# A change to a kernel

A Trainium2 kernel in raw Bass. Each change is traced through the code before it is run; then its result is given, and at the end why.

## The inputs

The reference program's inputs, by name, type and shape:

~~~text
x: float32 [16, 112, 256]
ctx_1024: float32 [16, 375, 256]
mask_Bx1xSxS2_if1: int32 [16, 1, 112, 375]
L0_attn_Wq: float32 [256, 256]
L0_attn_bq: float32 [256]
L0_attn_Wk: float32 [256, 256]
L0_attn_bk: float32 [256]
L0_attn_Wv: float32 [256, 256]
L0_attn_bv: float32 [256]
L0_attn_Wo: float32 [256, 256]
L0_xattn_Wq: float32 [256, 256]
L0_xattn_bq: float32 [256]
L0_xattn_Wk: float32 [256, 256]
L0_xattn_bk: float32 [256]
L0_xattn_Wv: float32 [256, 256]
L0_xattn_bv: float32 [256]
L0_xattn_Wo: float32 [256, 256]
L0_xattn_bo: float32 [256]
L0_ffn_gate_w: float32 [1024, 256]
L0_ffn_up_w: float32 [1024, 256]
L0_ffn_down_w: float32 [256, 1024]
L0_ffn_s_in: float32 [1]
L0_ffn_s_in_down: float32 [1]
~~~

## The kernel

This version passes the check below. Parts that the changes do not touch are left out, as marked.

~~~python
from contextlib import ExitStack
import concourse.bass as bass
from concourse import mybir
FP32, BF16, I32 = mybir.dt.float32, mybir.dt.bfloat16, mybir.dt.int32
RMAX = bass.bass_isa.ReduceOp.max
ALU, ACT, AX = mybir.AluOpType, mybir.ActivationFunctionType, mybir.AxisListType
B, TOK, D = 16, 112, 256
H, DH = 16, 16
KEYS = 375
NKC, KP = 3, 125
FF = 1024
P = 128
NE = D // P
HM = H // NE
NG, NJ = 4, 4
BLK = 16
NEG_SELF = -1.0e9
PEN = -(2.0 ** 100)
EPS = 1e-5
HALF = TOK // 2
SCALE = DH ** -0.5
EXP_BITS = 0x7F800000
FP4_MAX, FP8_MAX = 6.0, 448.0
class Count:
    def __init__(self):
        self.n, self.per_turn, self.turn = 0, 0, None
    def value(self):
        return self.n if self.turn is None else self.n + self.per_turn * self.turn
class Links(Count):
    def __init__(self, eng, sem):
        super().__init__()
        self.eng, self.sem = eng, sem
    def __call__(self, ins):
        self.n += 1
        ins.then_inc(self.sem, 1)
        self.eng.wait_ge(self.sem, self.value())
def wait(eng, sem, value):
# ... lines 38 to 45 stand in the diff
                return (c - s, (c - s) % 2, (c - s) // 2) if 0 <= c - s < B else None
            return 2 * i + (c - s), (c - s) % 2, i + (c - s) // 2
        return seq
    for t in range(first):
        before = [k.n for k in counts]
        step(at(None, t))
    start = [k.n for k in counts]
    for k, n in zip(counts, before):
        k.per_turn = 2 * (k.n - n)
    turns = (B - first) // 2
    with eng.Fori(0, turns) as i:
        for k in counts:
            k.turn = i
        step(at(i, first))
        step(at(i, first + 1))
    for k, n in zip(counts, start):
        assert k.n - n == k.per_turn
        k.turn, k.n = None, n + k.per_turn * turns
    for t in range(B, B + depth - 1):
        step(at(None, t))
def decoder_layer(nc, x, ctx_in, mask, a_wq, a_bq, a_wk, a_bk, a_wv, a_bv, a_wo,
                  c_wq, c_bq, c_wk, c_bk, c_wv, c_bv, c_wo, c_bo,
                  w_gate, w_up, w_down, s_in, s_in_down, out):
    with ExitStack() as stack:
        def sb(name, shape, dt=FP32):
            return stack.enter_context(nc.sbuf_tensor(name, shape, dt))
        def sem(name):
            return stack.enter_context(nc.semaphore(name))
        xs = sb("xs", [TOK, B, D])
        stats = sb("stats", [TOK, 2, 6])
        resid = sb("resid", [TOK, 2, D])
        mvt = sb("mvt", [TOK, 2, 2])
        mv = sb("mv", [TOK, B, 2])
# ... lines 79 to 81 left out
        identf = sb("identf", [P, P])
        identb = sb("identb", [P, P], BF16)
        own = sb("own", [P, HM])
        corners = sb("corners", [TOK, 4, TOK], BF16)
        raw = sb("raw", [P, 4, NE, D])
        wo_pad = sb("wo_pad", [P, NE, NG, NJ, 32])
        wqT, wkT, wvT = (sb(n, [P, NE, D]) for n in ("wqT", "wkT", "wvT"))
        wo = sb("wo", [P, NG, D])
        cq, ck, cv = (sb(n, [P, NE, D]) for n in ("cq", "ck", "cv"))
        cwo = sb("cwo", [P, NG, D])
        abq, abk, cbq, cbk = (sb(n, [P, NE]) for n in ("abq", "abk", "cbq", "cbk"))
        abv = sb("abv", [TOK, D])
# ... lines 94 to 96 left out
        xn = sb("xn", [TOK, 2, D])
        xnT = sb("xnT", [P, 2, NE, TOK])
# ... lines 99 to 102 left out
        ex = sb("ex", [P, 3, H, TOK])
        pT = sb("pT", [TOK, 2, H, TOK])
        oT = sb("oT", [P, 2, NG, TOK])
        negmax = sb("negmax", [P, 2, HALF], BF16)
        den = sb("den", [P, 3, TOK])
        rden = sb("rden", [P, 3, TOK])
# ... lines 109 to 113 left out
        scores = [stack.enter_context(nc.psum_tensor(f"scores{i}", [P, 2, 512], FP32)) for i in range(2)]
        head_out = stack.enter_context(nc.psum_tensor("head_out", [P, 512], FP32))
        small = stack.enter_context(nc.psum_tensor("small", [P, 512], FP32))
        wide = stack.enter_context(nc.psum_tensor("wide", [P, 2, 512], FP32))
        WB = 3 * 2 * FF // BLK // B
# ... lines 119 to 129 left out
        w_t = sb("w_t", [P, WB * BLK])
        w_e = sb("w_e", [P, WB * BLK])
        w_s = sb("w_s", [P, WB * BLK])
        r16 = sb("r16", [P, FF + D], BF16)
        def blocks(ap):
            return ap.rearrange("p (n s) -> p n s", s=BLK)
        def over_blocks(ap, rows, n):
            return ap.unsqueeze(2).to_broadcast([rows, n, BLK])
        def block_scales(dve, link, src, bufs, g0, g1):
            amax, sc, e, sc8, inv = bufs
            link(dve.tensor_reduce(amax, src, AX.X, ALU.max, apply_absolute_value=True))
            link(dve.scalar_tensor_tensor(out=sc, in0=amax, scalar=1.0 / FP4_MAX, in1=g0,
                                          op0=ALU.mult, op1=ALU.mult))
            link(dve.tensor_scalar(sc, sc, FP8_MAX, 0.0, ALU.min, ALU.max))
            link(dve.tensor_scalar(e.bitcast(I32), sc.bitcast(I32), EXP_BITS, None, ALU.bitwise_and))
            link(dve.tensor_scalar(e, e, 2.0 ** -6, 1.5 * 2.0 ** 20, ALU.max, ALU.mult))
            link(dve.tensor_tensor(amax, e, sc, ALU.add))
            link(dve.tensor_tensor(sc8, amax, e, ALU.subtract))
            link(dve.tensor_scalar(inv, sc8, 2.0 ** -9, None, ALU.max))
            link(dve.reciprocal(inv, inv))
            return dve.tensor_tensor(inv, inv, g1, ALU.mult)
# ... lines 151 to 163 left out
        with nc.Block() as block:
            @block.sync
            def _(sp):
                sp.dma_start(xs[:], x.rearrange("b t d -> t b d")).then_inc(ld_x, 16)
# ... lines 168 to 179 left out
                for dst, bias, rows in ((abv, a_bv, TOK), (cbv, c_bv, KP), (cbo, c_bo, TOK)):
                    sp.dma_start(dst[:], bias.unsqueeze(0).to_broadcast([rows, D])).then_inc(ld_c, 16)
                for n, s in enumerate((s_in, s_in_down)):
                    sp.dma_start(gs[:, n:n + 1], s.unsqueeze(0).to_broadcast([P, 1])).then_inc(ld_c, 16)
# ... lines 184 to 190 left out
            def _(pool):
                pool.memset(identf[:], 0.0).then_inc(pad0, 1)
# ... lines 193 to 201 left out
                pool.affine_select(out=own[:], in_=own[:], compare_op=ALU.is_ge, fill=0.0, base=0,
                                   pattern=[[-DH, HM]], channel_multiplier=1).then_inc(pool_link, 1)
# ... lines 204 to 207 left out
                pool.affine_select(out=own[:], in_=own[:], compare_op=ALU.is_ge, fill=0.0, base=DH - 1,
                                   pattern=[[DH, HM]], channel_multiplier=-1).then_inc(made, 1)
# ... lines 210 to 217 left out
            def _(pe):
# ... lines 219 to 228 left out
                for g in range(NG):
                    for a in range(NE):
                        o = ((g % 2) * NE + a) * P
                        last = pe.transpose(wide[:, g // 2, o:o + P], wo_pad[:, a, g].rearrange("p j d -> p (j d)"),
                                            identf[:])
# ... lines 234 to 236 left out
            def _(act):
                for n, dst in enumerate((wqT, wkT, wvT)):
                    act.wait_ge(w_ps, n + 1)
                    src = (scores[0][:, 0], scores[0][:, 1], scores[1][:, 0])[n]
                    act.copy(dst[:].rearrange("p a b -> p (a b)"), src[:, 0:NE * D]).then_inc(w_sb, 1)
                for n in range(2):
                    act.wait_ge(w_ps, 4 + n)
                    act.copy(wo[:, 2 * n:2 * n + 2].rearrange("p g f -> p (g f)"), wide[:, n, :]).then_inc(w_sb, 1)
            @block.vector
            def _(dve):
# ... lines 247 to 249 left out
                dve.memset(head_out[:], 0.0)
                dve.wait_ge(padded, 1)
                dve.wait_ge(ld_w, 64)
                dve.tensor_copy(wo_pad[:, :, :, :, 0:DH],
                                raw[:, 3].rearrange("p a (g j d) -> p a g j d", g=NG, j=NJ)).then_inc(padded, 1)
                dve.wait_ge(ld_x, 16)
                for b in range(B):
                    link(dve.bn_stats(stats[:, b % 2], xs[:, b, :]))
                    last = dve.bn_aggr(mv[:, b, :], stats[:, b % 2])
                link(last)
                dve.tensor_scalar(varp[:], mv[:, :, 1], EPS, None, ALU.add).then_inc(stats_done, 1)
                dve.wait_ge(ld_f, 48)
                for n in range(3):
                    dve.tensor_reduce(wmax[:, n:n + 1], raw_w[:, n], AX.X, ALU.max,
                                      apply_absolute_value=True).then_inc(w_max, 1)
                dve.wait_ge(w_gmax, 1)
                dve.wait_ge(ld_c, 16 * n_const)
                link(dve.reciprocal(glob[:, 0:3], gmax[:]))
                link(dve.tensor_scalar(glob[:, 0:3], glob[:, 0:3], FP8_MAX * FP4_MAX, None, ALU.mult))
                dve.tensor_scalar(alpha[:, 2:3], glob[:, 2:3], gs[:, 1:2], None, ALU.mult)
                link(dve.tensor_scalar(alpha[:, 0:2], glob[:, 0:2], gs[:, 0:1], None, ALU.mult))
                dve.reciprocal(alpha[:], alpha[:])
                for k, bit in enumerate((1.0, 1.0 + 2.0 ** -23)):
                    for n in range(3):
                        dve.tensor_scalar(g_w[:, k, n], ones[:], glob[:, n:n + 1], bit, ALU.mult, ALU.mult)
                    dve.tensor_scalar(g_x[:, k, 0:HB], ones[0:TOK, 0:HB], gs[0:TOK, 1:2], bit, ALU.mult, ALU.mult)
# ... lines 276 to 282 stand in the diff
        g_part = g_w[:].rearrange("p k w n -> p k (w n)").rearrange("p k (b n) -> p k b n", b=B)
        with nc.Block() as block:
            @block.vector
# ... lines 286 to 357 stand in the diff
                        wait(act, s["qz"], 2 * b - 2)
                        wait(act, s["s_ps"], 2 * b - 2)
                        for m in range(NE):
                            act.activation(qT[:, r, m], small[:, m * TOK:(m + 1) * TOK],
                                           ACT.Identity, bias=abq[:, m:m + 1]).then_inc(s["qT"], 1)
                        for m in range(NE):
                            last = act.activation(kT[:, r, m, 0:TOK], small[:, (NE + m) * TOK:(NE + m + 1) * TOK],
# ... lines 365 to 390 stand in the diff
                        for m in range(NE):
                            wait(pool, s["qT"], 2 * b + m + 1)
# ... lines 393 to 412 stand in the diff
                    b, r, _ = q
                    wait(pe, s["qz"], 2 * b + u + 1)
                    wait(pe, s["exp"], 2 * b + u - 1)
                    for a in range(2):
                        pe.matmul(scores[u][0:TOK, a, 0:4 * TOK], identb[0:TOK, 0:TOK],
                                  corners[:].rearrange("p h k -> p (h k)"), start=True, stop=False,
                                  skip_group_check=True)
                        for i in range(4):
                            last = pe.matmul(scores[u][0:TOK, a, i * TOK:(i + 1) * TOK], qz[:, r, u, 4 * a + i, :],
                                             kT[:, r, u, 0:TOK], start=False, stop=False, skip_group_check=True)
                    last.then_inc(s["s_ps"], 1)
                def less_max(q, u):
                    b, r, _ = q
                    wait(pe, s["max"], 2 * b + u + 1)
                    for a in range(2):
                        last = pe.matmul(scores[u][0:TOK, a, 0:4 * TOK], identb[0:TOK, 0:TOK],
                                         negmax[0:TOK, u, 4 * a:4 * a + 4].unsqueeze(2).to_broadcast([TOK, 4, TOK]),
                                         start=False, stop=True, skip_group_check=True)
                    last.then_inc(s["sm_ps"], 1)
                def transpose_probs(q, u):
                    b, r, _ = q
                    wait(pe, s["prob"], 2 * b + u + 1)
                    wait(pe, s["pT"], 2 * b + u)
                    for i in range(HM):
                        last = pe.transpose(wide[0:TOK, i // 4, (i % 4) * TOK:(i % 4 + 1) * TOK],
                                            ex[0:TOK, r, u * HM + i, :], identf[0:TOK, 0:TOK])
                    last.then_inc(s["pT_ps"], 1)
                uses = Count()
                def use_small():
                    if not isinstance(uses.value(), int) or uses.n:
# ... lines 443 to 456 stand in the diff
                        wait(pe, s["oT"], b)
                        for h in range(H):
                            g, j = h // NJ, h % NJ
                            last = pe.matmul(head_out[32 * j:32 * j + DH, g * TOK:(g + 1) * TOK],
# ... lines 461 to 480 stand in the diff
                        for n, w in enumerate((wqT, wkT)):
                            for m in range(NE):
                                o = (n * NE + m) * TOK
                                for c in range(NE):
                                    last = pe.matmul(small[:, o:o + TOK], w[:, c, m * P:(m + 1) * P], xnT[:, r, c, :],
# ... lines 486 to 501 stand in the diff
                pe.wait_ge(ld_c, 16 * n_const)
                staged(pe, step, 4, uses)
        def deviations(var_sem, pow_sem):
            with nc.Block() as block:
                @block.vector
                def _(dve):
                    dve.tensor_scalar(varp[:], mv[:, :, 1], EPS, None, ALU.add).then_inc(var_sem, 1)
                @block.gpsimd
                def _(pool):
                    pool.wait_ge(var_sem, 1)
                    pool.tensor_tensor(rstd[:, :, 0], varp[:], minus_half[:], ALU.pow).then_inc(pow_sem, 1)
        deviations(sem("var2"), sem("rstd2"))
        s = {n: sem("c_" + n) for n in (
            "ctx0", "ctx1", "mask0", "mask1", "xn", "pen", "xnT_ps", "small_read", "q_ps", "qT", "qz",
            "ctxT_ps", "wide_read", "k_ps", "v_ps", "s_ps", "max", "sm_ps", "exp", "rden", "prob",
            "pv", "oT", "y_ps", "link_d")}
        with nc.Block() as block:
            @block.sync
            def _(sp):
                def step(seq):
                    if q := seq(0):
                        b, r, half = q
                        wait(sp, s["ctxT_ps"], b - 1)
                        sp.dma_start(ctx_sb[:, r], ctx_in[b].rearrange("(p c) e -> p c e", c=NKC)
                                     ).then_inc(s[f"ctx{r}"], 16)
                        wait(sp, s["pen"], b - 1)
                        sp.dma_start(mask_sb[:, r], mask[b, 0]).then_inc(s[f"mask{r}"], 16)
                staged(sp, step, 1)
            @block.vector
            def _(dve):
                link = Links(dve, s["link_d"])
                def unit_max(q, kc, u):
                    b, r, _ = q
                    wait(dve, s["s_ps"], 6 * b + 2 * kc + u + 1)
                    dve.tensor_reduce(negmax[0:KP, u, :],
                                      scores[u][0:KP, :, 0:HM * HALF].rearrange("p a (h t) -> p t a h", h=HM),
                                      AX.XY, ALU.max, negate=True).then_inc(s["max"], 1)
                def head_sum(q, kc, u):
                    b, r, _ = q
                    half = slice(u * HALF, (u + 1) * HALF)
                    wait(dve, s["exp"], 6 * b + 2 * kc + u + 1)
                    link(dve.tensor_reduce(den[0:KP, kc, half], ex[0:KP, kc, :, half].rearrange("p h t -> p t h"),
                                           AX.X, ALU.add))
                    dve.reciprocal(rden[0:KP, kc, half], den[0:KP, kc, half]).then_inc(s["rden"], 1)
                def step(seq):
# ... lines 547 to 550 left out
                    if q := seq(0):
                        b, r, half = q
                        wait(dve, s["xnT_ps"], b - 1)
                        dve.tensor_scalar(xn[:, r], xs[:, b, :], mv[:, b, 0:1], rstd[:, b, 0:1],
                                          ALU.subtract, ALU.mult).then_inc(s["xn"], 1)
                    if q := seq(1):
# ... lines 557 to 559 left out
                        wait(dve, s["v_ps"], b + 1)
                        wait(dve, s["pv"], 3 * b - 3)
                        dve.tensor_tensor(v[0:KP, r, 0:2, :], wide[0:KP, 0, :].rearrange("p (c f) -> p c f", c=2),
                                          cbv[:].unsqueeze(1).to_broadcast([KP, 2, D]), ALU.add)
                        dve.tensor_tensor(v[0:KP, r, 2, :], wide[0:KP, 1, 0:D], cbv[:],
                                          ALU.add).then_inc(s["wide_read"], 1)
                        unit_max(q, 1, 0)
                        head_sum(q, 0, 1)
                    if q := seq(0):
                        b, r, half = q
                        wait(dve, s[f"mask{r}"], 16 * half + 16)
                        wait(dve, s["s_ps"], 6 * b - 6)
                        dve.tensor_scalar(pen[:, r], mask_sb[:, r].rearrange("t (p c) -> t c p", c=NKC), 0, PEN,
                                          ALU.is_equal, ALU.mult).then_inc(s["pen"], 1)
# ... lines 574 to 580 left out
                    if q := seq(2):
                        b, r, _ = q
                        wait(dve, s["y_ps"], b + 1)
# ... lines 584 to 586 left out
                        dve.tensor_scalar(xs[:, b, :], resid[:, r], 1.0, None, ALU.mult).then_inc(s["small_read"], 1)
# ... lines 588 to 591 left out
            def _(act):
                def unit_exp(q, kc, u):
                    b, r, _ = q
                    wait(act, s["sm_ps"], 6 * b + 2 * kc + u + 1)
                    wait(act, s["pv"], 3 * b + kc - 2)
                    act.activation(ex[0:KP, kc, :, u * HALF:(u + 1) * HALF].rearrange("p (a h) t -> p a h t", a=NE),
                                   scores[u][0:KP, :, 0:HM * HALF].rearrange("p a (h t) -> p a h t", h=HM),
                                   ACT.Exp).then_inc(s["exp"], 1)
                def step(seq):
                    if q := seq(0):
                        b, r, _ = q
                        wait(act, s["xnT_ps"], b + 1)
                        wait(act, s["q_ps"], b - 1)
                        act.copy(xnT[:, r].rearrange("p a t -> p (a t)"), small[:, 0:NE * TOK]
                                 ).then_inc(s["small_read"], 1)
# ... lines 607 to 609 left out
                    if q := seq(0):
                        b, r, _ = q
                        wait(act, s["ctxT_ps"], b + 1)
                        wait(act, s["v_ps"], b - 1)
                        act.copy(ctxT[:, r], wide[:, :, 0:KEYS]).then_inc(s["wide_read"], 1)
# ... lines 615 to 621 left out
                        act.sem_inc(s["small_read"], 1)
                    if q := seq(1):
                        unit_exp(q, 1, 0)
                    if q := seq(2):
                        b, r, _ = q
                        wait(act, s["pv"], 3 * b + 3)
                        wait(act, s["y_ps"], b - 1)
                        act.copy(oT[:, r].rearrange("p g t -> p (g t)"), head_out[:, 0:NG * TOK]).then_inc(s["oT"], 1)
# ... lines 630 to 632 left out
                    if q := seq(0):
                        b, r, _ = q
                        wait(act, s["k_ps"], b + 1)
                        wait(act, s["s_ps"], 6 * b - 6)
# ... lines 637 to 644 left out
            def _(pool):
                def normalise(q, kc):
                    b, r, _ = q
                    wait(pool, s["rden"], 6 * b + 2 * kc + 2)
                    pool.tensor_tensor(ex[0:KP, kc], ex[0:KP, kc],
                                       rden[0:KP, kc, :].unsqueeze(1).to_broadcast([KP, H, TOK]),
                                       ALU.mult).then_inc(s["prob"], 1)
                def step(seq):
                    if q := seq(2):
                        normalise(q, 2)
                    if q := seq(1):
                        normalise(q, 0)
                    if q := seq(0):
                        b, r, _ = q
                        wait(pool, s["s_ps"], 6 * b - 6)
                        wait(pool, s["qT"], 2 * b + 2)
                        for m in range(NE):
                            pool.tensor_tensor(qz[:, r, m], qT[:, r, m].unsqueeze(1).to_broadcast([P, HM, TOK]),
                                               own[:].unsqueeze(2).to_broadcast([P, HM, TOK]),
                                               ALU.mult).then_inc(s["qz"], 1)
                    if q := seq(1):
                        normalise(q, 1)
                staged(pool, step, 3)
            @block.tensor
            def _(pe):
                small_uses, wide_uses = Count(), Count()
                def use(region, uses):
                    if not isinstance(uses.value(), int) or uses.n:
                        pe.wait_ge(s[region], uses.value())
                    uses.n += 1
                def score(q, kc, u):
                    b, r, _ = q
                    wait(pe, s["exp"], 6 * b + 2 * kc + u - 1)
                    for m in range(NE):
                        pe.matmul(scores[u][0:KP, m, 0:HM * HALF], pen[:, r, kc, :],
                                  identb[0:TOK, u * HALF:(u + 1) * HALF].unsqueeze(1).to_broadcast([TOK, HM, HALF]),
                                  start=True, stop=False, skip_group_check=True)
                        last = pe.matmul(scores[u][0:KP, m, 0:HM * HALF], kT[:, r, m, kc * KP:(kc + 1) * KP],
                                         qz[:, r, m, :, u * HALF:(u + 1) * HALF],
                                         start=False, stop=False, skip_group_check=True)
                    last.then_inc(s["s_ps"], 1)
                def less_max(q, kc, u):
# ... lines 687 to 692 left out
                    last.then_inc(s["sm_ps"], 1)
                def head_outputs(q, kc):
                    b, r, _ = q
                    wait(pe, s["prob"], 3 * b + kc + 1)
                    if kc == 0:
                        wait(pe, s["oT"], b)
# ... lines 699 to 703 left out
                    last.then_inc(s["pv"], 1)
                def input_T(q):
                    b, r, _ = q
                    wait(pe, s["xn"], b + 1)
# ... lines 708 to 711 left out
                    last.then_inc(s["xnT_ps"], 1)
# ... lines 713 to 719 left out
                def context_T(q):
                    b, r, half = q
                    wait(pe, s[f"ctx{r}"], 16 * half + 16)
# ... lines 723 to 735 left out
                def value(q):
                    use("wide_read", wide_uses)
                    for kc in range(NKC):
                        for c in range(NE):
                            last = pe.matmul(wide[0:KP, kc // 2, (kc % 2) * D:(kc % 2 + 1) * D],
                                             ctxT[:, q[1], c, kc * KP:(kc + 1) * KP], cv[:, c, :],
                                             start=(c == 0), stop=(c == NE - 1))
                    last.then_inc(s["v_ps"], 1)
                def project(q):
                    b, r, _ = q
                    wait(pe, s["oT"], b + 1)
# ... lines 747 to 750 left out
                    last.then_inc(s["y_ps"], 1)
                def step(seq):
                    new, now, old = seq(0), seq(1), seq(2)
                    if now:
                        wait(pe, s["qz"], 2 * now[0] + 2)
                        wait(pe, s["pen"], now[0] + 1)
                        wait(pe, s["wide_read"], wide_uses.value())
# ... lines 758 to 811 left out
        with nc.Block() as block:
            @block.vector
            def _(dve):
# ... lines 815 to 820 left out
                def step(seq):
                    if q := seq(1) or seq(3):
                        turn = seq(1)[0] if seq(1) else seq(3)[0] + 2
                        wait(dve, s["q"], turn)
                        block_scales(dve, link, blocks(unit[:, q[1]]), ublk, g_x[:, 0], g_x[:, 1]
                                     ).then_inc(s["scales"], 1)
                    if seq(0):
                        normal(seq(0))
                    if seq(4):
                        output(seq(4))
                    if q:
                        wait(dve, s["t"], turn + 1)
                        round_fp4(dve, link, unit_t, unit_e, r16u).then_inc(s["fp4"], 1)
                    if q := seq(2):
                        b, r, _ = q
                        wait(dve, s["silu"], b + 1)
                        wait(dve, s["up_ps"], b + 1)
                        dve.scalar_tensor_tensor(
                            out=unit[:, r, 0:FF].rearrange("p (a f) -> p a f", a=2), in0=scores[1][0:TOK],
                            scalar=alpha[0:TOK, 1:2], in1=silu[:, r].rearrange("p (a f) -> p a f", a=2),
                            op0=ALU.mult, op1=ALU.mult).then_inc(s["hidden"], 1)
                        dve.wait_ge(s["hidden"], b + 1)
                def output(q):
                    b, r, half = q
                    wait(dve, s["y_ps"], b + 1)
                    if not isinstance(b, int) or b >= 2:
                        dve.wait_ge(s[f"out{r}"], 16 * half)
                    dve.scalar_tensor_tensor(out=ores[:, r], in0=wide[0:TOK, 1, 0:D],
                                             scalar=alpha[0:TOK, 2:3], in1=xs[:, b, :],
                                             op0=ALU.mult, op1=ALU.add).then_inc(s["y"], 1)
                staged(dve, step, 5, link)
            @block.gpsimd
            def _(pool):
                def step(seq):
                    if q := seq(0) or seq(2):
                        r = q[1]
                        turn = seq(0)[0] if seq(0) else seq(2)[0] + 2
                        wait(pool, s["scales"], turn + 1)
                        pool.tensor_tensor(blocks(unit_t), blocks(unit[:, r]), over_blocks(ublk[4], TOK, HB + XB),
                                           ALU.mult).then_inc(s["t"], 1)
                        wait(pool, s["fp4"], turn + 1)
                        wait(pool, s["xT_ps"], turn - 1)
                        wait(pool, s["hT_ps"], turn - 3)
                        pool.tensor_tensor(blocks(qv[:, r]), blocks(r16u), over_blocks(ublk[3], TOK, HB + XB),
                                           ALU.mult).then_inc(s["q"], 1)
                staged(pool, step, 3)
            @block.scalar
            def _(act):
                for n, dst in enumerate((gateT, upT, downT)):
                    act.wait_ge(s["T_ps"], n + 1)
                    act.copy(dst[:].rearrange("p a b -> p (a b)"),
                             wide[:].rearrange("p a b -> p (a b)").bitcast(BF16)).then_inc(s["T"], 1)
                def step(seq):
                    if q := seq(0):
                        b, r, _ = q
                        wait(act, s["xT_ps"], b + 1)
                        wait(act, s["up_ps"], b - 1)
                        act.copy(xT[:, r].rearrange("p a t -> p (a t)"),
                                 small[:].bitcast(BF16)[:, 0:NE * TOK]).then_inc(s["xT"], 1)
                    if q := seq(2):
                        b, r, _ = q
                        wait(act, s["hT_ps"], b + 1)
                        wait(act, s["y_ps"], b - 1)
                        act.copy(hT[:, r].rearrange("p a t -> p (a t)"),
                                 wide[:, 0, :].bitcast(BF16)[:, 0:FF // P * TOK]).then_inc(s["hT"], 1)
                    if q := seq(0):
                        b, r, _ = q
                        wait(act, s["up_ps"], b + 1)
                        wait(act, s["hidden"], b - 1)
                        act.activation(silu[:, r].rearrange("p (a f) -> p a f", a=2), scores[0][0:TOK],
                                       ACT.Silu, scale=alpha[0:TOK, 0:1]).then_inc(s["silu"], 1)
                staged(act, step, 3)
            @block.tensor
            def _(pe):
# ... lines 895 to 909 left out
                def step(seq):
# ... lines 911 to 940 left out
                    if old:
# ... lines 942 to 947 left out
                        last.then_inc(s["y_ps"], 1)
                staged(pe, step, 3)
            @block.sync
            def _(sp):
                def step(seq):
                    if q := seq(3):
                        b, r, _ = q
                        wait(sp, s["y"], b + 1)
                        sp.dma_start(out[b], ores[:, r]).then_inc(s[f"out{r}"], 16)
# ... lines 957 to 977 left out
~~~

## The check

Each version is built for the chip and then run in the instruction-level simulator with its race detector on. The run must end, and the outputs must be finite and agree with the reference within bounds. A version can fail by a data race, a semaphore race, a deadlock, NaN or inf, wrong values, a read of memory that it has not written, or a refusal by the build. The simulator fills memory that was never written with NaN and refuses most reads of bytes that still belong to an earlier tile. The race detector takes semaphore waits and drains, with what follows from them, as order. Queue order serves between TensorE's matmuls and transposes, except in the row-tile case below; on another engine it does not order a compute instruction's write after an earlier compute instruction's read, whatever the distance. It also counts as data races, when nothing orders them, two engines on one PSUM bank and 32-partition quadrant, reads included; two matmuls from different row tiles of one tiling mode into one bank and quadrant; and two Pool instructions in which different Q7 cores both read or both write the same 16 partitions, the cores being counted from each operand's start partition. A wait on an engine's compute instruction covers its earlier compute instructions. Most reads of SBUF or PSUM bytes last written under another tensor's name are refused, padding included.

## Change 1, to the kernel above

~~~diff
--- before.py
+++ after.py
@@ -38,8 +38,7 @@
     if isinstance(value, int) and value <= 0:
         return
     eng.wait_ge(sem, value)
-def staged(eng, step, depth, *counts):
-    first = 4
+def staged(eng, step, depth, *counts, first=4):
     def at(i, c):
         def seq(s):
             if i is None:
@@ -276,7 +275,7 @@
                     dve.tensor_scalar(g_x[:, k, HB:], ones[0:TOK, 0:XB], gs[0:TOK, 0:1], bit, ALU.mult, ALU.mult)
         s = {n: sem("a_" + n) for n in (
             "xn", "xnT_ps", "small_read", "qk_ps", "qT", "qz", "v_ps", "s_ps", "max", "sm_ps", "exp",
-            "rden", "prob", "pT_ps", "pT", "pv", "oT", "y_ps", "link_d", "w_scale", "w_t")}
+            "rden", "prob", "pT_ps", "pT", "pv", "oT", "y_ps", "y_read", "link_d", "w_scale", "w_t")}
         wblk = [x[:, 0:WB] for x in blk]
         w_part = raw_w[:].rearrange("p w f -> p (w f)").rearrange("p (b f) -> p b f", b=B)
         q_part = q_w[:].rearrange("p w f -> p (w f)").rearrange("p (b f) -> p b f", b=B)
@@ -286,72 +285,88 @@
             def _(dve):
                 link = Links(dve, s["link_d"])
                 dve.wait_ge(rstd_done, 1)
-                def step(seq):
+                def half_max(q, u):
+                    b, r, _ = q
+                    wait(dve, s["s_ps"], 2 * b + u + 1)
+                    dve.tensor_reduce(negmax[0:TOK, u, 0:HM],
+                                      scores[u][0:TOK, :, 0:4 * TOK].rearrange("p a (h k) -> p a h k", h=4),
+                                      AX.X, ALU.max, negate=True).then_inc(s["max"], 1)
+                def half_sum(q, u):
+                    b, r, _ = q
+                    wait(dve, s["exp"], 2 * b + u + 1)
+                    link(dve.tensor_reduce(den[0:TOK, u, 0:HM], ex[0:TOK, r, u * HM:(u + 1) * HM],
+                                           AX.X, ALU.add))
+                    dve.reciprocal(rden[0:TOK, u, 0:HM], den[0:TOK, u, 0:HM]).then_inc(s["rden"], 1)
+                def step(seq):
+                    if q := seq(3):
+                        half_sum(q, 1)
+                    if q := seq(1):
+                        b, r, _ = q
+                        link(dve.tensor_scalar(w_s[:], w_part[:, b], 1.0, None, ALU.mult))
+                        block_scales(dve, link, blocks(w_s[:]), wblk, g_part[:, 0, b],
+                                     g_part[:, 1, b]).then_inc(s["w_scale"], 1)
+                    if q := seq(2):
+                        half_max(q, 0)
+                    if q := seq(4):
+                        b, r, _ = q
+                        wait(dve, s["y_ps"], b + 1)
+                        dve.tensor_tensor(resid[:, r], xs[:, b, :], small[0:TOK, 0:D],
+                                          ALU.add).then_inc(s["y_read"], 1)
+                        dve.wait_ge(s["y_read"], b + 1)
+                        link(dve.bn_stats(stats[:, r], resid[:, r]))
+                        dve.tensor_scalar(xs[:, b, :], resid[:, r], 1.0, None, ALU.mult)
+                        link(dve.bn_aggr(mvt[:, r], stats[:, r]))
+                        dve.tensor_scalar(mv[:, b, :], mvt[:, r], 1.0, None, ALU.mult)
+                    if q := seq(2):
+                        half_sum(q, 0)
+                        half_max(q, 1)
+                        b, r, _ = q
+                        wait(dve, s["v_ps"], b + 1)
+                        wait(dve, s["pv"], b - 1)
+                        dve.tensor_tensor(v[0:TOK, r, 0, :], small[0:TOK, 0:D], abv[:], ALU.add).then_inc(s["small_read"], 1)
                     if q := seq(0):
                         b, r, _ = q
                         wait(dve, s["xnT_ps"], b - 1)
                         dve.tensor_scalar(xn[:, r], xs[:, b, :], mv[:, b, 0:1], rstd[:, b, 0:1],
                                           ALU.subtract, ALU.mult).then_inc(s["xn"], 1)
                     if q := seq(1):
-                        b, r, _ = q
-                        wait(dve, s["s_ps"], 2 * b + 1)
-                        dve.tensor_reduce(negmax[0:TOK, 0, 0:HM],
-                                          scores[0][0:TOK, :, 0:4 * TOK].rearrange("p a (h k) -> p a h k", h=4),
-                                          AX.X, ALU.max, negate=True).then_inc(s["max"], 1)
-                    if q := seq(0):
-                        b, r, _ = q
-                        link(dve.tensor_scalar(w_s[:], w_part[:, b], 1.0, None, ALU.mult))
-                        block_scales(dve, link, blocks(w_s[:]), wblk, g_part[:, 0, b],
-                                     g_part[:, 1, b]).then_inc(s["w_scale"], 1)
-                    if q := seq(3):
-                        b, r, _ = q
-                        wait(dve, s["y_ps"], b + 1)
-                        link(dve.tensor_tensor(resid[:, r], xs[:, b, :], small[0:TOK, 0:D], ALU.add))
-                        link(dve.bn_stats(stats[:, r], resid[:, r]))
-                        dve.tensor_scalar(xs[:, b, :], resid[:, r], 1.0, None, ALU.mult).then_inc(s["small_read"], 1)
-                        link(dve.bn_aggr(mvt[:, r], stats[:, r]))
-                        dve.tensor_scalar(mv[:, b, :], mvt[:, r], 1.0, None, ALU.mult)
-                    if q := seq(1):
-                        b, r, _ = q
-                        wait(dve, s["exp"], 2 * b + 1)
-                        link(dve.tensor_reduce(den[0:TOK, 0, 0:HM], ex[0:TOK, r, 0:HM], AX.X, ALU.add))
-                        dve.reciprocal(rden[0:TOK, 0, 0:HM], den[0:TOK, 0, 0:HM]).then_inc(s["rden"], 1)
-                        wait(dve, s["s_ps"], 2 * b + 2)
-                        dve.tensor_reduce(negmax[0:TOK, 1, 0:HM],
-                                          scores[1][0:TOK, :, 0:4 * TOK].rearrange("p a (h k) -> p a h k", h=4),
-                                          AX.X, ALU.max, negate=True).then_inc(s["max"], 1)
-                        wait(dve, s["v_ps"], b + 1)
-                        wait(dve, s["pv"], b - 1)
-                        dve.tensor_tensor(v[0:TOK, r, 0, :], small[0:TOK, 0:D], abv[:], ALU.add).then_inc(s["small_read"], 1)
-                        wait(dve, s["exp"], 2 * b + 2)
-                        link(dve.tensor_reduce(den[0:TOK, 1, 0:HM], ex[0:TOK, r, HM:H], AX.X, ALU.add))
-                        dve.reciprocal(rden[0:TOK, 1, 0:HM], den[0:TOK, 1, 0:HM]).then_inc(s["rden"], 1)
-                    if q := seq(0):
                         b, r, _ = q
                         wait(dve, s["w_t"], b + 1)
                         link(round_fp4(dve, link, w_t[:], w_e[:], r16[:, 0:WB * BLK]))
                         dve.tensor_tensor(q_part[:, b].rearrange("p (n s) -> p n s", s=BLK),
                                           blocks(r16[:, 0:WB * BLK]), over_blocks(wblk[3], P, WB), ALU.mult)
-                staged(dve, step, 4, link)
+                staged(dve, step, 5, link, first=6)
             @block.scalar
             def _(act):
-                def step(seq):
+                def half_exp(q, u):
+                    b, r, _ = q
+                    wait(act, s["sm_ps"], 2 * b + u + 1)
+                    wait(act, s["pT_ps"], 2 * b - 3 + u)
+                    act.activation(ex[0:TOK, r, u * HM:(u + 1) * HM].rearrange("p (a h) t -> p a (h t)", a=2),
+                                   scores[u][0:TOK, :, 0:4 * TOK], ACT.Exp).then_inc(s["exp"], 1)
+                def half_pT(q, u):
+                    b, r, _ = q
+                    wait(act, s["pT_ps"], 2 * b + u + 1)
+                    wait(act, s["pv"], b - 1)
+                    act.copy(pT[:, r, u * HM:(u + 1) * HM].rearrange("p (a h) t -> p a (h t)", a=2),
+                             wide[0:TOK, :, 0:4 * TOK]).then_inc(s["pT"], 1)
+                def step(seq):
+                    if q := seq(3):
+                        b, r, _ = q
+                        wait(act, s["pv"], b + 1)
+                        wait(act, s["y_ps"], b - 1)
+                        act.copy(oT[:, r].rearrange("p g t -> p (g t)"), head_out[:, 0:NG * TOK]).then_inc(s["oT"], 1)
                     if q := seq(0):
                         b, r, _ = q
                         wait(act, s["xnT_ps"], b + 1)
                         wait(act, s["v_ps"], b - 1)
                         act.copy(xnT[:, r].rearrange("p a t -> p (a t)"), small[:, 0:NE * TOK]).then_inc(s["small_read"], 1)
-                    if q := seq(3):
-                        b, r, _ = q
-                        wait(act, s["pv"], b + 1)
-                        wait(act, s["y_ps"], b - 1)
-                        act.copy(oT[:, r].rearrange("p g t -> p (g t)"), head_out[:, 0:NG * TOK]).then_inc(s["oT"], 1)
-                    if q := seq(2):
-                        b, r, _ = q
-                        wait(act, s["pT_ps"], 2 * b + 1)
-                        wait(act, s["pv"], b - 1)
-                        act.copy(pT[:, r, 0:HM].rearrange("p (a h) t -> p a (h t)", a=2),
-                                 wide[0:TOK, :, 0:4 * TOK]).then_inc(s["pT"], 1)
+                    if q := seq(2):
+                        half_pT(q, 0)
+                    if q := seq(1):
+                        half_exp(q, 0)
+                    if q := seq(2):
+                        half_pT(q, 1)
                     if q := seq(0):
                         b, r, _ = q
                         wait(act, s["qk_ps"], b + 1)
@@ -365,26 +380,26 @@
                                                   ACT.Identity, bias=abk[:, m:m + 1])
                         last.then_inc(s["small_read"], 1)
                     if q := seq(1):
-                        b, r, _ = q
-                        wait(act, s["sm_ps"], 2 * b + 1)
-                        wait(act, s["pT_ps"], 2 * b - 3)
-                        act.activation(ex[0:TOK, r, 0:HM].rearrange("p (a h) t -> p a (h t)", a=2),
-                                       scores[0][0:TOK, :, 0:4 * TOK], ACT.Exp).then_inc(s["exp"], 1)
-                    if q := seq(2):
-                        b, r, _ = q
-                        wait(act, s["pT_ps"], 2 * b + 2)
-                        act.copy(pT[:, r, HM:H].rearrange("p (a h) t -> p a (h t)", a=2),
-                                 wide[0:TOK, :, 0:4 * TOK]).then_inc(s["pT"], 1)
-                    if q := seq(1):
-                        b, r, _ = q
-                        wait(act, s["sm_ps"], 2 * b + 2)
-                        wait(act, s["pT_ps"], 2 * b - 2)
-                        act.activation(ex[0:TOK, r, HM:H].rearrange("p (a h) t -> p a (h t)", a=2),
-                                       scores[1][0:TOK, :, 0:4 * TOK], ACT.Exp).then_inc(s["exp"], 1)
+                        half_exp(q, 1)
                 staged(act, step, 4)
             @block.gpsimd
             def _(pool):
-                def step(seq):
+                def normalise(q, u):
+                    b, r, _ = q
+                    wait(pool, s["rden"], 2 * b + u + 1)
+                    half = ex[0:TOK, r, u * HM:(u + 1) * HM]
+                    pool.tensor_tensor(half, half, rden[0:TOK, u, 0:HM].unsqueeze(2).to_broadcast([TOK, HM, TOK]),
+                                       ALU.mult).then_inc(s["prob"], 1)
+                def step(seq):
+                    if q := seq(2):
+                        normalise(q, 1)
+                    if q := seq(0):
+                        b, r, _ = q
+                        wait(pool, s["w_scale"], b + 1)
+                        pool.tensor_tensor(blocks(w_t[:]), blocks(w_s[:]), over_blocks(wblk[4], P, WB),
+                                           ALU.mult).then_inc(s["w_t"], 1)
+                    if q := seq(1):
+                        normalise(q, 0)
                     if q := seq(0):
                         b, r, _ = q
                         wait(pool, s["s_ps"], 2 * b - 2)
@@ -393,20 +408,7 @@
                             pool.tensor_tensor(qz[:, r, m], qT[:, r, m].unsqueeze(1).to_broadcast([P, HM, TOK]),
                                                own[:].unsqueeze(2).to_broadcast([P, HM, TOK]),
                                                ALU.mult).then_inc(s["qz"], 1)
-                    if q := seq(0):
-                        b, r, _ = q
-                        wait(pool, s["w_scale"], b + 1)
-                        pool.tensor_tensor(blocks(w_t[:]), blocks(w_s[:]), over_blocks(wblk[4], P, WB),
-                                           ALU.mult).then_inc(s["w_t"], 1)
-                    if q := seq(1):
-                        b, r, _ = q
-                        for u in range(2):
-                            wait(pool, s["rden"], 2 * b + u + 1)
-                            half = ex[0:TOK, r, u * HM:(u + 1) * HM]
-                            pool.tensor_tensor(half, half,
-                                               rden[0:TOK, u, 0:HM].unsqueeze(2).to_broadcast([TOK, HM, TOK]),
-                                               ALU.mult).then_inc(s["prob"], 1)
-                staged(pool, step, 4)
+                staged(pool, step, 3)
             @block.tensor
             def _(pe):
                 def score(q, u):
@@ -443,14 +445,6 @@
                         pe.wait_ge(s["small_read"], uses.value())
                     uses.n += 1
                 def step(seq):
-                    if q := seq(0):
-                        b, r, _ = q
-                        wait(pe, s["xn"], b + 1)
-                        use_small()
-                        for c in range(NE):
-                            last = pe.transpose(small[:, c * TOK:(c + 1) * TOK], xn[:, r, c * P:(c + 1) * P],
-                                                identf[0:TOK, 0:TOK])
-                        last.then_inc(s["xnT_ps"], 1)
                     if q := seq(3):
                         b, r, _ = q
                         wait(pe, s["pT"], 2 * b + 2)
@@ -461,20 +455,43 @@
                                              v[0:TOK, r, 0, h * DH:(h + 1) * DH], pT[:, r, h, :],
                                              start=(g == 0), stop=True, skip_group_check=True)
                         last.then_inc(s["pv"], 1)
-                    if q := seq(1):
+                    if q := seq(0):
+                        b, r, _ = q
+                        wait(pe, s["xn"], b + 1)
+                        use_small()
+                        for c in range(NE):
+                            last = pe.transpose(small[:, c * TOK:(c + 1) * TOK], xn[:, r, c * P:(c + 1) * P],
+                                                identf[0:TOK, 0:TOK])
+                        last.then_inc(s["xnT_ps"], 1)
+                    if q := seq(1):
+                        if not seq(0):
+                            pe.wait_ge(s["small_read"], uses.value())
                         score(q, 0)
+                    if q := seq(2):
+                        transpose_probs(q, 0)
                     if q := seq(3):
                         b, r, _ = q
                         wait(pe, s["oT"], b + 1)
-                        use_small()
+                        pe.wait_ge(s["small_read"], uses.value())
                         for g in range(NG):
                             last = pe.matmul(small[0:TOK, 0:D], oT[:, r, g, :], wo[:, g, :],
                                              start=(g == 0), stop=(g == NG - 1))
                         last.then_inc(s["y_ps"], 1)
-                    if q := seq(2):
-                        transpose_probs(q, 0)
                     if q := seq(1):
                         less_max(q, 0)
+                        score(q, 1)
+                        if seq(3):
+                            wait(pe, s["y_read"], seq(3)[0] + 1)
+                        b, r, _ = q
+                        use_small()
+                        for c in range(NE):
+                            last = pe.matmul(small[0:TOK, 0:D], xnT[:, r, c, :], wvT[:, c, :],
+                                             start=(c == 0), stop=(c == NE - 1))
+                        last.then_inc(s["v_ps"], 1)
+                    elif seq(3):
+                        wait(pe, s["y_read"], seq(3)[0] + 1)
+                    if q := seq(2):
+                        transpose_probs(q, 1)
                     if q := seq(0):
                         b, r, _ = q
                         use_small()
@@ -486,16 +503,6 @@
                                                      start=(c == 0), stop=(c == NE - 1))
                         last.then_inc(s["qk_ps"], 1)
                     if q := seq(1):
-                        score(q, 1)
-                    if q := seq(2):
-                        transpose_probs(q, 1)
-                    if q := seq(1):
-                        b, r, _ = q
-                        use_small()
-                        for c in range(NE):
-                            last = pe.matmul(small[0:TOK, 0:D], xnT[:, r, c, :], wvT[:, c, :],
-                                             start=(c == 0), stop=(c == NE - 1))
-                        last.then_inc(s["v_ps"], 1)
                         less_max(q, 1)
                 pe.wait_ge(w_sb, 5)
                 pe.wait_ge(made, 4)
~~~

### Trace

1. The hunks, in order.
   - `staged` gains `first=4` as a keyword.
   - A semaphore `y_read` is added.
   - DVE gets `half_max` and `half_sum`, runs at depth 5 with `first=6`, and has its stages shifted: weights at seq(1), maxima, first sum and v at seq(2), second sum at seq(3), y at seq(4). It touches negmax, den, rden, resid, stats, xs, mv, `small` and wblk.
   - ACT reorders the oT, xnT, half_pT and half_exp pieces.
   - Pool splits `normalise` per half, with half 1 at seq(2), and runs at depth 3.
   - PE moves the head outputs first, takes y out of `uses`, adds waits on `small_read` and `y_read`, and puts v before qk.

2. `staged` with `first=6, depth=5`. The prologue runs t=0..5, then (16-6)//2 = 5 turns run t=6..15, and the epilogue `range(B, B + depth - 1)` runs t=16..19. `per_turn` is twice the growth of `link` at the last prologue step. At t=5 all of seq(0)..seq(4) are live (seq(4) is b=1), so both y links and both sums are counted. With first=4 the y links would be missing at t=3; the new value avoids that. In the loop seq(4) gives b=2i+2, r=0, which is consistent parity. PE and ACT (depth 4) end at t=18 and Pool (depth 3) at t=17, so every stage reaches b=15.

3. `small_read` counts. The uses per item are xnT, v and qk. The increments are the ACT xnT copy, the DVE v addition and the last kT activation: three against three. y now increments `y_read` only. Every PE wait is for all uses issued so far, so no smaller set of increments can meet it. At t=3 the y wait includes xnT(3). At t=16 PE waits 47 before score and y, then v makes 48; at t=17 and t=18 the y wait is 48.

4. Is the one bank of `small` safe? In PE step t: xnT(t) is written after k(t-1) was read. y(t-3) follows `pe.wait_ge(s["small_read"], uses.value())`, so ACT has read xnT(t). v(t-1) follows `wait(pe, s["y_read"], seq(3)[0] + 1)`, so DVE has read y. qk(t) follows v's read through `use_small`. At t=17 and t=18 the `elif seq(3)` wait stands between y and the next y. Reads by ACT and DVE never meet, since each needs a PE write gated on the other's read.

5. Can the `y_read` wait deadlock? PE step t needs DVE's y(t-3), which is in DVE step t+1. Before it there stand `half_sum(t-2,1)`, needing exp(t-2,1) from ACT step t-1; the scales of w(t), which need nothing new; and `half_max(t-1,0)`, needing score(t-1,0), earlier in PE step t. DVE step t ended with v(t-2) (PE step t-1), xn(t) and w_t(t-1) (Pool step t-1). All lie behind PE's wait, so it is reached. At t=17, DVE step 18 does half_sum(15,1), then y(14); at t=18, DVE step 19 does y(15).

6. The other cross waits.
   - Pool step t: normalise(t-2,1) needs the head of DVE step t+1; w(t) needs its scales; normalise(t-1,0) needs its later half_sum, after exp(t-1,0); qz(t) needs qT from ACT step t, after qk.
   - ACT step t runs half_pT(t-2,0), half_exp(t-1,0), half_pT(t-2,1), qk(t), half_exp(t-1,1). PE issues transposes 0, less_max 0, transposes 1, qk, less_max 1, in the same order.
   - Start: Pool step 0 needs w_scale 1 from DVE step 1, which needs only xn(0) before it; then w_t(0) lets DVE leave step 1. Pool step 1 needs half_sum(0,0) in DVE step 2, whose scores need qz(0). No cycle appears.

7. Counter order with split halves. `prob` goes (b,0) at Pool step b+1, then (b,1) at the head of step b+2, then (b+1,0). `rden` goes the same way on DVE. The values 2b+u+1 therefore match.

8. Is `rden[u]` overwritten while Pool reads the previous item? half_sum(b,u) waits exp 2b+u+1. ACT issues half_exp(b,u) after half_pT(b-1,u), which waited `pT_ps` 2(b-1)+u+1; PE's transposes there waited `prob` for (b-1,u). Pool's read is thus finished, for both halves.

9. negmax, scores and ex. half_max(b,u) waits for score(b,u), issued on PE after less_max(b-1,u), so negmax was read. score(b,u) waits exp 2b+u-1: exp(b-1,0) for u=0, and exp(b-1,1) at 2b for u=1. half_exp(b,u) waits `2 * b - 3 + u`, the transposes of (b-2,u), whose chain includes normalise and half_sum.

10. kT before score: qz does not cover it, as the kT activations come after qT's. For t=1..15 the earlier `use_small` waits for k(t-1); at t=16 the `if not seq(0)` line does. v[r] before pv: qk's `use_small` in step t covers v(t-1); for v(15) the y wait at t=17 covers it, and pv(15) runs at t=18. v's rewrite waits pv b-1, the readers of b-2.

11. DVE same-engine hazards. The removed link on resid is replaced by `dve.wait_ge(s["y_read"], b + 1)` before bn_stats. The Trainium skill states that a same-engine read after write needs a semaphore; this wait supplies it. The xs write comes after the bn_stats link, which covers the earlier xs read. The un-incremented xs copy and its resid read are covered by the bn_aggr link. The last q_part product reads wblk[3] without a link, but the next step's w_s link comes after it and before `sc8` is rewritten. w_s is rewritten only after `w_t` was waited for. The den rewrite has links between.

12. pT, oT and head_out: half_pT waits pv b-1 for both halves; oT waits y_ps b-1; pv waits oT b, so head_out was read. `wide` is rewritten after pT 2b+u. xnT(t) waits v_ps t-1, so v(t-2) and the earlier qk(t-2) have finished reading. New operands keep their old engines, shapes and start partitions, and Pool's operands start at partition 0.

13. Weighing. No fault survives. The riskiest new access is DVE's read of y from `small` one step later than before, against PE's v matmul; `wait(pe, s["y_read"], seq(3)[0] + 1)` closes it, with the order in step 5 keeping it free of deadlock. The residual risk is in omitted lines. The forecast is a pass.

Verdict before the run: it passes the check (chance of passing: 88 in 100).

### Result

The version passed the check.

## Why change 1 passed

A near version failed with a data race:

~~~text
PsumBankConflict: PSUM bank conflict (core 0): PE WRITE(small) and the earlier DVE READ(small) both use PSUM bank 5, partitions 0-31, and nothing orders them: the earlier instruction is DVE instruction #523 and engine PE is only synchronized with DVE instructions through #522.
Prior Instruction I-915 : DVE TensorTensor wait:S[a_pv]>=14 out=[dt.float32@v_set+768:[[1536, 112], [1, 256]]] in=[dt.float32@small_set:[[512, 112], [1, 256]], dt.float32@abv_set:[[256, 112], [1, 256]]] op=AluOpType.add  update:S[a_small_read]++1
[cut]
~~~

From that version to this one:

~~~diff
--- before.py
+++ after.py
@@ -473,6 +473,5 @@
                         b, r, _ = q
                         wait(pe, s["oT"], b + 1)
-                        if not isinstance(b, int) or seq(0) or seq(1):
-                            pe.wait_ge(s["small_read"], uses.value())
+                        pe.wait_ge(s["small_read"], uses.value())
                         for g in range(NG):
                             last = pe.matmul(small[0:TOK, 0:D], oT[:, r, g, :], wo[:, g, :],
~~~

The easiest place to break is PE's y product into `small` in the epilogue. At t=17, seq(3) is b=14 while seq(0) and seq(1) are empty. The last write to `small` before it is v(15), issued at t=16. DVE reads that v in its own step 17. PE's `wait(pe, s["oT"], b + 1)` orders y(14) after ACT's oT copy and says nothing of DVE's v addition. The line that does is the unconditional `pe.wait_ge(s["small_read"], uses.value())`: three uses for each of 16 items make 48, which needs the increment of v(15).

The near version kept that wait only under `if not isinstance(b, int) or seq(0) or seq(1):`, which is false at t=17. The message names the DVE TensorTensor with `wait:S[a_pv]>=14`, an input from `small` and `abv`, and `a_small_read` as its update: the addition for b=15, whose wait is `b - 1`. PE knew DVE only through #522, likely the maximum for (15, 1), which `less_max` had waited for.

The message gives the rule: two engines on one PSUM bank and quadrant must be ordered. The Trainium skill's PSUM page calls the same thing a hardware error. In the kernel before the change, y called `use_small()`, which held the wait.

The trace in hindsight. Step 3 decided it: "at t=17 and t=18 the y wait is 48" recounts correctly (16 × 3), and that value includes the read of v(15). Step 10 leans on the same wait for v(15) before pv(15).

One false detail, in step 4: "At t=17 and t=18 the `elif seq(3)` wait stands between y and the next y". This holds at t=17 only; at t=18 the y is y(15), the last.

Step 13 named the read of y against the v product as the riskiest access; the near version's run broke at the mirror pair, y's write against the read of v. The pass settles the deadlock doubt of steps 5 and 6 for the simulator, and step 13's doubt about omitted lines there. No run shows it on a chip.

To carry over. When a shared PSUM region's wait is made conditional on pipeline stages, or a use is taken out of the counted uses, walk the drain steps where the other stages are empty. Check that the wait before each remaining write still counts the last read by every other engine.
